# A change to a kernel

A Trainium2 kernel in raw Bass. Each change is traced through the code before it is run; then its result is given, and at the end why.

## The inputs

The reference program's inputs, by name, type and shape:

~~~text
x: float32 [8, 512, 256]
condB_tauraws: float32 [8]
cond_256: float32 [8, 64]
condB_bn2: float32 [8]
cond_1024: float32 [8, 256]
itok_B_0_2: int32 [8]
L0_cond_tau_ctx: float32 []
L0_cond_Wg: float32 [256, 512]
L0_cond_bg: float32 [256]
L0_cond_Wn1: float32 [64, 256]
L0_cond_bn1: float32 [64]
L0_cond_Wsoma: float32 [256, 256]
L0_cond_bsoma: float32 [256]
L0_cond_Wtemp: float32 [256, 256]
L0_cond_btemp: float32 [256]
L0_cond_Wout: float32 [256, 256]
L0_cond_gamma: float32 [256]
L0_cond_beta: float32 [256]
L1_cond_expert_wi: float32 [4, 256, 1024]
L1_cond_expert_wo: float32 [4, 1024, 256]
L1_cond_share_wi: float32 [3, 256, 1024]
L1_cond_share_wo: float32 [3, 1024, 256]
L1_cond_gate_vecs: float32 [3, 4]
L1_cond_gate_w1: float32 [1024, 256]
L1_cond_gate_w2: float32 [256, 4]
~~~

## The kernel

This version passes the check below. Parts that the changes do not touch are left out, as marked.

~~~python
from contextlib import ExitStack
import numpy as np
import concourse.bass as bass
from concourse import mybir
ALU = mybir.AluOpType
ACT = mybir.ActivationFunctionType
F32 = mybir.dt.float32
F32R = mybir.dt.float32r
I32 = mybir.dt.int32
AX_X = mybir.AxisListType.X
P = 128
B, T, E = 8, 512, 256
CT = E // P
D = 8
# ... lines 15 to 22 left out
UF = F // 2
UT = UF // P
UNITS = FFNS * F // UF
TPF = F // P
SLOTS = FFNS * TPF
LAG = 2
# ... lines 29 to 36 stand in the diff
PLAN_TENSOR = {
    0.5: ["mod_hidden"], 1.5: ["soma"], 2.5: ["mod", "gate_hidden"], 4.5: ["wgate"],
# ... lines 39 to 76 stand in the diff
TILE_RESTS = {2: 0, 3: 1, 26: 2, 27: 3, 33: 4, 34: 5, 44: 6, 45: 7}
# ... lines 78 to 83 stand in the diff
          "mix0", "mix1", "mix2", "mix3", "store"}
def later(count):
    return not isinstance(count, int) or count > 0
def final(f):
    return isinstance(f, int) and f == B - 1
class Period:
    def __init__(self, n, f, n_parity, f_parity, aux_before, plans=PLANS):
        self.n, self.f, self.n_parity, self.f_parity, self.plans = n, f, n_parity, f_parity, plans
# ... lines 92 to 97 left out
        self.aux = [{name: aux_before[m] + i for i, name in enumerate(order)} for m, order in enumerate(orders)]
# ... lines 99 to 104 left out
def build(nc, x, w_ctx, params, types_row, types_all, shared_wi, shared_wo, expert_wi, expert_wo,
# ... lines 106 to 109 left out
    with ExitStack() as ctx:
        def sb(name, shape, dt=F32):
            return ctx.enter_context(nc.sbuf_tensor(name, shape, dt))
        def sem(name):
            return ctx.enter_context(nc.semaphore(name))
        def sems(name, n):
            return [sem(f"{name}{i}") for i in range(n)]
# ... lines 117 to 119 left out
        wo = sb("wo", [P, 2, 2, UT * E], F32R)
# ... lines 121 to 123 left out
        wc_hi = sb("wc_hi", [P, W_ALL], F32R)
        wc_lo = sb("wc_lo", [P, W_ALL], F32R)
        gw1 = sb("gw1", [P, 8, E])
        par = sb("par", [P, C_ALL])
        types_sb = sb("types_sb", [1, B], I32)
        types_b = sb("types_b", [P, B], I32)
# ... lines 130 to 143 stand in the diff
        trace = sb("trace", [P, CT, T])
        modh = sb("modh", [P, T])
        modh_hi = sb("modh_hi", [P, T], F32R)
        modh_lo = sb("modh_lo", [P, T], F32R)
        mod = sb("mod", [D, T])
        modb = sb("modb", [P, 2, 2, T])
        normed = sb("normed", [P, TT, E])
        ident = sb("ident", [P, P])
        ones = sb("ones", [P, P])
        alpha = sb("alpha", [P, D + 1])
        blend_w = sb("blend_w", [P, CT, D])
# ... lines 155 to 175 left out
        ps_up = [ctx.enter_context(nc.psum_tensor(f"ps_up{i}", [P, T], F32)) for i in range(NU)]
        ps_down = [ctx.enter_context(nc.psum_tensor(f"ps_down{i}", [P, T], F32)) for i in range(CT)]
        ps_aux = [ctx.enter_context(nc.psum_tensor(f"ps_aux{i}", [P, T], F32)) for i in range(2)]
        par_loaded = sem("par_loaded")
        types_loaded = sem("types_loaded")
        wc_loaded = sems("wc_loaded", len(W_PARTS))
# ... lines 182 to 186 left out
        wc_hi_ready = sem("wc_hi_ready")
        wc_hi_last = sem("wc_hi_last")
        wc_ready = sems("wc_ready", len(W_PARTS))
# ... lines 190 to 198 left out
        ex_kept = sems("ex_kept", 2)
# ... lines 200 to 205 left out
        hid_ready = sem("hid_ready")
        down_done = sem("down_done")
        y_ready = sem("y_ready")
        experts_ready = sem("experts_ready")
        aux_ready = sems("aux_ready", 2)
        aux_free = sems("aux_free", 2)
# ... lines 212 to 220 stand in the diff
        modh_split = sem("modh_split")
        mod_ready = sem("mod_ready")
        mod_stored = sem("mod_stored")
        modb_loaded = sems("modb_loaded", 2)
        wgate_ready = sem("wgate_ready")
        gated_ready = sem("gated_ready")
        ema_in = sem("ema_in")
# ... lines 228 to 241 left out
        x2_ready = sem("x2_ready")
# ... lines 243 to 248 left out
        gate_soft = sem("gate_soft")
# ... lines 250 to 263 left out
        open_wgate = sem("open_wgate")
        open_wsig = sem("open_wsig")
# ... lines 266 to 268 left out
        open_modb = sems("open_modb", D // 2)
# ... lines 270 to 275 left out
        open_temp_split = sem("open_temp_split")
        open_tgate = sem("open_tgate")
        open_tsig = sem("open_tsig")
# ... lines 279 to 285 stand in the diff
        open_x1_done = sem("open_x1_done")
        open_out = sem("open_out")
        open_stats = sem("open_stats")
# ... lines 289 to 293 left out
        open_base = sem("open_base")
        open_x2_hi = sem("open_x2_hi")
        open_x2_split = sem("open_x2_split")
        def f32(ap):
            return ap.bitcast(F32)
# ... lines 299 to 301 left out
        wo_hi, wo_lo = wo[:, :, 0, :], wo[:, :, 1, :]
        select = gpart[0:D, :].rearrange("d (s p) -> d s p", s=OPEN_SPREAD)
# ... lines 304 to 312 stand in the diff
            return par[:, c + i:c + i + 1]
        def drive(eng, mixture, beside):
# ... lines 315 to 318 left out
            def run(b, parity, p, last):
                for k in range(SLOTS):
                    for s in p.steps(eng, k):
                        beside(s, k, p)
                    mixture(b, k, parity, last)
# ... lines 324 to 331 left out
            last = Period(None, B - 2, None, 0, [first.uses[m] + (B - 2) * uses[m] for m in range(2)])
# ... lines 333 to 344 left out
        def _(sp):
# ... lines 346 to 395 left out
            def load_wo(b, u):
                b, u, count, buf = unit_of(b, u)
                source = split_source(wo_kept, split_wo, b, u)
# ... lines 399 to 407 stand in the diff
                    if k == 0:
                        keep_wi(0)
# ... lines 410 to 457 left out
            sp.dma_start(mod_scratch, mod[:, :]).then_inc(mod_stored, 16)
            sp.wait_ge(mod_stored, 16)
            for i in range(len(W_PARTS)):
                sp.wait_ge(wc_ready[i], 1)
            for q in range(OPEN_SPREAD // 2, D // 2):
# ... lines 463 to 476 stand in the diff
            for c in range(CT):
                sp.wait_ge(last_stored[c], 16)
        @block.tensor
        def _(pe):
            def product(ps, w_hi, w_lo, x_hi, x_lo, start, stop):
                pe.matmul(ps, w_hi, x_hi, start=start, stop=False)
                pe.matmul(ps, w_hi, x_lo, start=False, stop=False)
                return pe.matmul(ps, w_lo, x_hi, start=False, stop=stop)
            def up(b, k, parity, tokens=slice(0, T), done=True):
                u, j = k // UT, k % UT
                if k == 0 and tokens.stop == T:
# ... lines 488 to 492 left out
                ps = ps_up[k % NU][:, tokens]
                for c in range(CT):
                    at = slice(c * UF + j * P, c * UF + (j + 1) * P)
                    mm = product(ps, wi_hi[:, u % 2, at], wi_lo[:, u % 2, at], x2_hi[:, parity, c, tokens],
# ... lines 497 to 499 left out
            def down(b, k):
# ... lines 501 to 507 left out
                for c in range(CT):
                    at = slice(j * E + c * P, j * E + (c + 1) * P)
# ... lines 510 to 513 left out
                    mm = product(ps_down[c][:, :], wo_hi[:, u % 2, at], wo_lo[:, u % 2, at], hid_hi[:, k % NU, :],
# ... lines 515 to 525 left out
            def modulation(ps):
                at = slice(W_N2, W_N2 + P)
                pe.matmul(ps, wc_hi[:, at], modh_hi[:, :], start=True, stop=False)
                return pe.matmul(ps, wc_hi[0:H1, at], modh_lo[0:H1, :], start=False, stop=True)
            def project(p, stage, terms):
                for m in range(CT):
                    if later(p.aux[m][stage]):
                        pe.wait_ge(aux_free[m], p.aux[m][stage])
                    for i, (w, xh, xl) in enumerate(terms):
# ... lines 535 to 540 stand in the diff
                c_terms = lambda w: [(w + c * E, ct_hi[:, c, :], ct_lo[:, c, :]) for c in range(CT)]
# ... lines 542 to 548 stand in the diff
                        at = slice(W_N1 + c * P, W_N1 + (c + 1) * P)
                        mm = product(ps_aux[0][:, :], wc_hi[:, at], wc_lo[:, at], xg_hi[:, c, :], xg_lo[:, c, :],
                                     c == 0, c == CT - 1)
                    mm.then_inc(aux_ready[0], 1)
                elif step == "mod":
                    pe.wait_ge(modh_split, n + 1)
                    if later(p.aux[1]["mod"]):
# ... lines 556 to 563 stand in the diff
                elif step == "out":
                    pe.wait_ge(sg_split, n)
                    for t in range(TT):
                        bank = t // 2
                        if t % 2 == 0:
                            if later(p.aux[bank]["out"]):
                                pe.wait_ge(aux_free[bank], p.aux[bank]["out"])
                        for c in range(CT):
                            tok = slice(t * P, (t + 1) * P)
                            at = slice(W_OUT + c * E, W_OUT + (c + 1) * E)
                            mm = product(ps_aux[bank][:, (t % 2) * E:(t % 2 + 1) * E], xg_hi[:, c, tok],
# ... lines 575 to 577 left out
                elif step == "turn":
                    pe.wait_ge(normed_ready, n)
                    for c in range(CT):
                        if later(p.aux[c]["turn"]):
                            pe.wait_ge(aux_free[c], p.aux[c]["turn"])
                        for t in range(TT):
                            mm = pe.transpose(ps_aux[c][:, t * P:(t + 1) * P], normed[:, t, c * P:(c + 1) * P], ident[:, :])
# ... lines 585 to 590 left out
            def context(ps, w, xh, xl, start, stop, m=0):
                at = slice(w + m * P, w + (m + 1) * P)
                return product(ps, wc_hi[:, at], wc_lo[:, at], xh, xl, start, stop)
# ... lines 594 to 596 left out
            def next_x_terms(bank, w, m):
                pe.wait_ge(open_x1_split, 1)
                pe.wait_ge(open_tsig, 2 + 2 * m)
                stride = P if w == W_N1 else E
                for c in range(CT):
                    mm = context(bank[:, :], w + c * stride, x2_hi[:, 1, c, :], x2_lo[:, 1, c, :], c == 0, c == CT - 1, m)
                return mm
            def opening():
                pe.wait_ge(consts_ready, 1)
                fill("x")
                pe.wait_ge(wc_ready[0], 1)
                pe.wait_ge(x_ready, 1)
                for c in range(CT):
                    mm = context(ps_up[0][:, :], W_N1 + c * P, xg_hi[:, c, :], xg_lo[:, c, :], c == 0, c == CT - 1)
# ... lines 611 to 627 stand in the diff
                    pe.matmul(ps_up[d][:, :], select[:, d, :], mod[:, :], start=True, stop=True).then_inc(open_spread, 1)
                pe.wait_ge(wc_ready[2], 1)
                for m in range(CT):
                    for c in range(CT):
                        mm = context(ps_up[2 + m][:, :], W_SOMA + c * E, xg_hi[:, c, :], xg_lo[:, c, :], c == 0,
                                     c == CT - 1, m)
                    mm.then_inc(open_soma, 1)
                for d in range(D - 1):
                    for c in range(CT):
                        at = d * CT + c
                        pe.wait_ge(open_diag, at + 1)
# ... lines 639 to 643 left out
                for m in range(CT):
                    for c in range(CT):
                        pe.wait_ge(open_temp_split, c + 1)
                        mm = context(ps_aux[m][:, :], W_TEMP + c * E, ct_hi[:, c, :], ct_lo[:, c, :], c == 0,
# ... lines 648 to 661 left out
                for h in range(2):
# ... lines 663 to 668 left out
                    for c in range(CT):
                        for t in range(2):
                            mm = pe.transpose(ps_up[2 + h][:, c * HALF + t * P:c * HALF + (t + 1) * P],
# ... lines 672 to 684 left out
            fill("mix", ps_aux[1])
            pe.wait_ge(experts_ready, B * 2)
            for at, i in enumerate(MIX_ORDER):
                pe.wait_ge(final_diag, at + 1)
                mm = pe.matmul(ps_aux[1][:, FINAL_OWN:T], final_gates[:, i * P:(i + 1) * P],
                               y[:, y_at(i, (B - 1) % 2), 1, FINAL_OWN:T], start=(at == 0), stop=(at == 3))
            mm.then_inc(final_sum, 1)
        @block.scalar
        def _(act):
# ... lines 694 to 700 stand in the diff
                    act.wait_ge(up_done, (u - 1) * UT)
                if u > 1:
                    act.wait_ge(wi_kept[u % 2], 16 * (u // 2))
                hi(wi_hi[:, u % 2, :], raw_wi[:, u % 2, :]).then_inc(wi_hi_ready, 1)
            def wo_round(u):
# ... lines 706 to 710 left out
                hi(wo_hi[:, u % 2, :], raw_wo[:, u % 2, :]).then_inc(wo_hi_ready, 1)
# ... lines 712 to 729 left out
            def mixture(b, k, parity, last):
# ... lines 731 to 734 left out
                elif not last:
# ... lines 736 to 740 left out
                    wi_round(m + 2)
                if b * SLOTS + k in TILE_ROUNDS:
# ... lines 743 to 756 stand in the diff
                        act.activation(soma[:, c, :], ps_aux[c][:, :], ACT.Gelu, bias=col(C_BSOMA, c))\
                            .then_inc(aux_free[c], 1)
                elif step == "mod_hidden":
                    act.wait_ge(aux_ready[0], p.aux[0]["mod_hidden"] + 1)
                    act.activation(modh[:, :], ps_aux[0][:, :], ACT.Gelu, bias=col(C_BN1)).then_inc(aux_free[0], 1)
                    act.wait_ge(aux_free[0], p.aux[0]["mod_hidden"] + 1)
                    hi(modh_hi[:, :], modh[:, :]).then_inc(modh_hi_ready, 1)
                elif step == "mod":
                    act.wait_ge(aux_ready[1], p.aux[1]["mod"] + 1)
                    act.activation(mod[:, :], ps_aux[1][0:D, :], ACT.Sigmoid, bias=par[0:D, C_BN2:C_BN2 + 1])\
# ... lines 767 to 777 stand in the diff
                    hi(both(ct_hi), both(temporal)).then_inc(temp_hi_ready, 1)
                elif step == "sg_hi":
                    act.wait_ge(sg_ready, (n - 1) * 2 + 2)
                    hi(both(xg_hi), both(gates)).then_inc(sg_hi_ready, 1)
                elif step == "ln_sqrt":
                    act.wait_ge(meanvar_ready, n)
                    act.activation(std[:, :], meanvar[:, :, 1], ACT.Sqrt, bias=eps[:, :]).then_inc(std_ready, 1)
                elif step == "turn":
                    if later((n - 1) * 16):
# ... lines 787 to 794 left out
                elif step == "gate_exp":
                    act.wait_ge(gate_max, f + 1)
                    act.activation(gsig[:, :], logits[:, :], ACT.Sigmoid, bias=gmax[:, :]).then_inc(gate_sig, 1)
            def fetch_table(function):
                act.activation(warmth[:, :], eps[:, :], function).then_inc(warm, 1)
            def opening():
                act.wait_ge(par_loaded, 16)
                act.activation(alpha[:, :], par[:, C_TAU:C_TAU + D + 1], ACT.Exp).then_inc(alpha_exp, 1)
                act.wait_ge(consts_ready, 1)
                for c in range(CT):
                    act.activation(blend_w[:, c, :], par[:, C_BLEND + c * D:C_BLEND + (c + 1) * D], ACT.Exp,
                                   bias=soft[:, c:c + 1], accum_out=soft[:, 2 + c:3 + c]).then_inc(alpha_exp, 1)
                for t in range(TYPES):
                    act.activation(pairs[:, t, :], par[:, C_GV + t * NE:C_GV + (t + 1) * NE], ACT.Exp,
# ... lines 809 to 821 stand in the diff
                hi(modh_hi[:, :], modh[:, :]).then_inc(modh_hi_ready, 1)
                act.wait_ge(warm, 1)
                fetch_table(ACT.Sigmoid)
                for c in range(CT):
                    if c == 1:
# ... lines 827 to 834 stand in the diff
                    for c in range(CT):
                        at = d * CT + c
                        act.activation(diag[:, at * P:(at + 1) * P], ident[:, :], ACT.Copy, scale=blend_w[:, c, d:d + 1])\
                            .then_inc(open_diag, 1)
                for c in range(CT):
                    act.wait_ge(open_soma, c + 1)
                    act.activation(soma[:, c, :], ps_up[2 + c][:, :], ACT.Gelu, bias=col(C_BSOMA, c))
# ... lines 842 to 849 stand in the diff
                    tile_round(j)
                for c in range(CT):
# ... lines 852 to 858 stand in the diff
                        act.activation(gates[:, c, half(h)], ps_aux[c][:, half(h)], ACT.Sigmoid, bias=col(C_BTEMP, c))\
                            .then_inc(open_tsig, 1)
                    for h in range(2):
                        act.wait_ge(open_sg, 2 * c + h + 1)
                        hi(xg_hi[:, c, half(h)], gates[:, c, half(h)]).then_inc(open_sg_hi, 1)
                act.wait_ge(warm, 3)
                fetch_table(ACT.Sqrt)
                def x2_round(h):
                    act.wait_ge(x2_ready, h + 1)
                    hi(x2_hi[:, 0, :, half(h)], x2[:, 0, :, half(h)]).then_inc(open_x2_hi, 1)
# ... lines 869 to 887 left out
            act.wait_ge(gate_soft, B * 6)
# ... lines 889 to 891 left out
        @block.vector
        def _(dve):
# ... lines 894 to 900 stand in the diff
                                         ALU.max, ALU.subtract).then_inc(hid_ready, 1)
            def wi_rest(u):
                dve.wait_ge(wi_hi_ready, u + 1)
                lo(wi_lo[:, u % 2, :], raw_wi[:, u % 2, :], wi_hi[:, u % 2, :]).then_inc(wi_ready, 1)
            def wo_rest(u):
                dve.wait_ge(wo_hi_ready, u + 1)
                lo(wo_lo[:, u % 2, :], raw_wo[:, u % 2, :], wo_hi[:, u % 2, :]).then_inc(wo_ready, 1)
            def tile_rest(j):
                dve.wait_ge(ex_hi_ready, j + 1)
                lo(ex[:, j % 2, 1, :].bitcast(F32R), ex[:, j % 2, 1, :], ex[:, j % 2, 0, :]).then_inc(ex_lo_ready, 1)
            def add_expert_b(b, tokens, done, tiles=range(CT)):
# ... lines 912 to 920 left out
            def shared_gate_part(b, parity):
                dve.wait_ge(y_ready, b * 8 + 6)
                for i, q in enumerate((2, 3, 4, 5, 6, 7)):
                    first = y[:, y_at(q // 2, parity), q % 2, 0:1]
                    if i == 0:
                        last = dve.tensor_scalar(gpart[:, :], gw1[:, q, :], first, None, ALU.mult)
# ... lines 927 to 949 left out
            def mix(f, parity, i):
                at = MIX_ORDER.index(i)
                if at == 0:
                    dve.wait_ge(gate_soft, f * 6 + 6)
                for c in range(CT):
                    if at:
                        dve.wait_ge(mixed, f * 8 + (2 * at - 1 + c))
                    dve.scalar_tensor_tensor(x2[:, parity, c, :], y[:, y_at(i, parity), c, :], g[:, i:i + 1], x2[:, parity, c, :],
                                             ALU.mult, ALU.add).then_inc(mixed, 1)
            def final_mix(parity):
                dve.wait_ge(gate_soft, (B - 1) * 6 + 6)
                dve.wait_ge(experts_ready, B * 2)
                for at, i in enumerate(MIX_ORDER):
                    for c, tokens in ((0, slice(0, T)), (1, slice(0, FINAL_OWN))):
                        if at:
                            dve.wait_ge(mixed, (B - 1) * 8 + (2 * at - 1 + c))
                        dve.scalar_tensor_tensor(x2[:, parity, c, tokens], y[:, y_at(i, parity), c, tokens], g[:, i:i + 1],
                                                 x2[:, parity, c, tokens], ALU.mult, ALU.add).then_inc(mixed, 1)
# ... lines 968 to 973 stand in the diff
                dve.wait_ge(ema_in, (n - 1) * (2 * D) + (2 * d + 1 + c))
                scan = dve.tensor_tensor_scan(trace_of(d)[:, c, :], alpha[:, d:d + 1].broadcast_to([P, T]), trace_of(d)[:, c, :],
                                              0.0, ALU.mult, ALU.add)
# ... lines 977 to 1003 stand in the diff
                        dve.wait_ge(gated_ready, n * 2 + 2)
                    if d % 2 == 0:
                        dve.wait_ge(modb_loaded[d // 2 % 2], (n - 1) * 32 + 16 * (d // 4 + 1))
                    for c in range(CT):
                        if d:
                            dve.wait_ge(ema_sum, (n - 1) * (2 * D) + (2 * d - 1 + c))
                        dve.scalar_tensor_tensor(trace_of(d)[:, c, :], modb[:, d // 2 % 2, d % 2, :], blend_w[:, c, d:d + 1],
                                                 gates[:, c, :], ALU.mult, ALU.mult).then_inc(ema_in, 1)
                    ema_scan(n, d, 0)
                elif step.startswith("ema_out"):
# ... lines 1014 to 1029 left out
                elif step == "ln_stats":
# ... lines 1031 to 1035 left out
                    for t in range(TT):
                        last = dve.bn_aggr(meanvar[:, t, :], stats[:, t, :])
                    last.then_inc(meanvar_ready, 1)
                elif step == "ln_norm":
# ... lines 1040 to 1042 left out
                    for t in range(TT):
                        last = dve.tensor_scalar(normed[:, t, :], ps_aux[t // 2][:, (t % 2) * E:(t % 2 + 1) * E],
                                                 meanvar[:, t, 0:1], rstd[:, t:t + 1], ALU.subtract, ALU.mult)
                        if t % 2 == 1:
                            last.then_inc(aux_free[t // 2], 1)
                    dve.wait_ge(aux_free[1], p.aux[1]["out"] + 1)
                    dve.nop().then_inc(normed_ready, 1)
# ... lines 1050 to 1056 stand in the diff
                    lo(both(x2_lo[:, p.n_parity, :, :]), both(x2[:, p.n_parity, :, :]),
                       both(x2_hi[:, p.n_parity, :, :])).then_inc(x2_split, 1)
                elif step == "gate_part":
# ... lines 1060 to 1063 left out
                    for i, q in ((6, 0), (7, 1)):
                        dve.wait_ge(gate_part, f * 8 + i)
                        dve.scalar_tensor_tensor(gpart[:, :], gw1[:, q, :], y[:, 0, q, 0:1], gpart[:, :], ALU.mult,
                                                 ALU.add).then_inc(gate_part, 1)
# ... lines 1068 to 1094 left out
                elif final(f):
                    if step == "mix0":
                        final_mix(p.f_parity)
                elif step in ("mix0", "mix1", "mix2", "mix3"):
                    mix(f, p.f_parity, int(step[-1]))
            done = [0]
            def step(ins):
                done[0] += 1
                ins.then_inc(consts_chain, 1)
            def sync():
                dve.wait_ge(consts_chain, done[0])
            def maxima_and_decays():
# ... lines 1107 to 1112 stand in the diff
                                       AX_X, ALU.max, negate=True))
                sync()
                step(dve.tensor_scalar(soft[:, 4:7], soft[:, 10:13], 10.0, None, ALU.mult))
# ... lines 1116 to 1118 left out
                step(dve.tensor_scalar(alpha[:, :], alpha[:, :], 1.0, None, ALU.add))
                sync()
                step(dve.reciprocal(alpha[:, :], alpha[:, :]))
# ... lines 1122 to 1167 left out
            def open_norm_in(h):
# ... lines 1169 to 1171 left out
                for t in range(2):
                    dve.wait_ge(open_stats, 2 * h + t + 1)
                    last = dve.bn_aggr(meanvar[:, 2 * h + t, :], stats[:, 2 * h + t, :])
                last.then_inc(open_meanvar, 1)
            def open_norm_out(h):
# ... lines 1177 to 1180 left out
                for t in range(2):
                    at = 2 * h + t
                    last = dve.tensor_scalar(normed[:, at, :], ps_up[h][:, t * E:(t + 1) * E], meanvar[:, at, 0:1],
                                             rstd[:, at:at + 1], ALU.subtract, ALU.mult)
                last.then_inc(open_normed, 1)
            def open_residual(h):
                dve.wait_ge(open_base, CT)
                dve.wait_ge(open_turn, h + 1)
                for c in range(CT):
                    last = dve.scalar_tensor_tensor(x2[:, 0, c, half(h)], ps_up[2 + h][:, c * HALF:(c + 1) * HALF],
                                                    col(C_GAMMA, c), x2[:, 0, c, half(h)], ALU.mult, ALU.add)
                last.then_inc(x2_ready, 1)
            def open_x2_lo(h):
                dve.wait_ge(open_x2_hi, h + 1)
# ... lines 1195 to 1228 stand in the diff
                    if d + 1 < D:
                        open_input(d + 1)
                    open_scan(d)
                total = open_traces[(D - 1) % len(open_traces)]
                for c in range(CT):
                    dve.wait_ge(open_trace, (D - 1) * CT + c + 1)
                    dve.wait_ge(open_sum, (D - 2) * CT + c + 1)
                    dve.wait_ge(blend_ready, CT)
                    dve.scalar_tensor_tensor(total[:, c, :], total[:, c, :], blend_w[:, c, D - 1:D], ps_down[c][:, :],
                                             ALU.mult, ALU.add).then_inc(open_temp, 1)
                for c in range(CT):
# ... lines 1240 to 1246 stand in the diff
                        dve.tensor_tensor(gates[:, c, half(h)], gates[:, c, half(h)], soma[:, c, half(h)], ALU.mult)\
                            .then_inc(open_sg, 1)
                    for h in range(2):
                        dve.wait_ge(open_sg_hi, 2 * c + h + 1)
                        lo(xg_lo[:, c, half(h)], gates[:, c, half(h)], xg_hi[:, c, half(h)]).then_inc(open_sg_split, 1)
# ... lines 1252 to 1351 left out
~~~

## The check

Each version is built for the chip and then run in the instruction-level simulator with its race detector on. The run must end, and the outputs must be finite and agree with the reference within bounds. A version can fail by a data race, a semaphore race, a deadlock, NaN or inf, wrong values, a read of memory that it has not written, or a refusal by the build. The simulator fills memory that was never written with NaN and refuses most reads of bytes that still belong to an earlier tile.

## Change 1, to the kernel above

~~~diff
--- before.py
+++ after.py
@@ -29,8 +29,8 @@
 NU = 4
 TT = T // P
 LN_EPS = 1e-5
-W_N1, W_N2, W_GATE, W_SOMA, W_TEMP, W_OUT, W_ALL = np.cumsum(
-    [0, CT * P, P, 2 * CT * E, CT * E, CT * E, CT * E]).tolist()
+W_N1, W_N2, W_GATE, W_SUM, W_SOMA, W_TEMP, W_OUT, W_ALL = np.cumsum(
+    [0, CT * P, P, CT * E, CT * E, CT * E, CT * E, CT * E]).tolist()
 W_PARTS = (slice(0, W_GATE), slice(W_GATE, W_SOMA), slice(W_SOMA, W_ALL))
 (C_BG, C_BSOMA, C_BTEMP, C_GAMMA, C_BETA, C_BN1, C_BN2, C_BLEND, C_TAU, C_GV, C_ALL) = np.cumsum(
     [0, CT, CT, CT, CT, CT, 1, 1, CT * D, D + 1, TYPES * NE]).tolist()
@@ -39,38 +39,39 @@
     25.5: ["tgate"], 28.5: ["out"], 32: ["turn"],
 }
 PLAN_SCALAR = {
-    1: ["mod_hidden"], 2: ["soma"], 3: ["mod"], 4: ["gate_exp"], 5: ["wgate"],
+    1: ["mod_hidden"], 2: ["soma"], 3: ["mod"], 4: ["gate_exp"], 5.5: ["wgate"],
     24.5: ["temp_hi"], 26: ["tgate"], 27: ["sg_hi"], 29.5: ["ln_sqrt"], 33: ["turn"], 34.5: ["x2_hi"],
-    36: ["next_x_hi"], 38.5: ["next_ctx_hi"],
+    36: ["next_x_hi"],
 }
 PLAN_VECTOR = {
     0.5: ["gate_part"], 1.5: ["mod_hidden_lo"], 3.5: ["gate_logits"],
-    4.5: ["gate_soft", "mix1", "mix2"], 5.5: ["mix3"], 6: ["gated"], 6.5: ["mix0"],
+    4.5: ["gate_soft", "mix1"], 5: ["wgate_scan"], 5.5: ["mix2", "mix3"], 6: ["gated"], 6.5: ["mix0"],
     24.5: ["temp_lo"], 26.5: ["sg"], 27: ["sg_lo"], 29: ["ln_stats"], 30: ["ln_norm"], 33.5: ["x2"], 35: ["x2_lo"],
-    36.5: ["next_x_lo"], 37: ["next_ctx_scan"], 39: ["next_ctx_lo"],
+    36.5: ["next_x_lo"],
 }
 for _d in range(D):
     PLAN_VECTOR[7.5 + 2 * _d] = [f"ema_in{_d}"]
     PLAN_VECTOR[8.5 + 2 * _d] = [f"ema_out{_d}"]
 PLAN_SYNC = {
-    3: ["mod"], 4: ["modb0", "modb1"], 8: ["store"], 10: ["modb2"], 14: ["modb3"], 34: ["next_x"],
+    3: ["mod"], 4: ["modb0", "modb1"], 8: ["store"], 10: ["modb2"], 14: ["modb3"], 20.5: ["next_x"],
 }
 PLANS = {"sync": PLAN_SYNC, "tensor": PLAN_TENSOR, "scalar": PLAN_SCALAR, "vector": PLAN_VECTOR, "gpsimd": {}}
 def from_slot(plan, first, head):
     return {**head, **{k: names for k, names in plan.items() if k >= first}}
 FIRST_PLANS = {
-    "sync": from_slot(PLAN_SYNC, 8, {1: ["mod"], 1.5: ["modb0", "modb1"]}),
-    "tensor": {0.5: ["mod"], 3.5: ["wgate"], 27: ["tgate"], 30: ["out"], 33.5: ["turn"]},
-    "scalar": {0: ["x_hi"], 0.5: ["mod"], 1.5: ["ctx_hi"], 4: ["wgate"], 25.5: ["temp_hi"], 27.5: ["tgate"], 28.5: ["sg_hi"],
-               31: ["ln_sqrt"], 34.5: ["turn"], 35.5: ["x2_hi"], 37: ["next_x_hi"], 39.5: ["next_ctx_hi"]},
-    "vector": {0: ["mod_hidden_lo"], 0.5: ["ctx_scan", "x_lo"], 2: ["ctx_lo"], 4.5: ["gated"],
+    "sync": {**from_slot(PLAN_SYNC, 8, {1: ["mod"], 1.5: ["modb0", "modb1"]}), 26.5: ["next_x"]},
+    "tensor": {0.5: ["mod"], 1.5: ["wgate"], 27: ["tgate"], 30: ["out"], 33.5: ["turn"]},
+    "scalar": {0.5: ["mod"], 2.5: ["wgate"], 25.5: ["temp_hi"], 27.5: ["tgate"], 28.5: ["sg_hi"],
+               31: ["ln_sqrt"], 34.5: ["turn"], 35.5: ["x2_hi"], 37: ["next_x_hi"]},
+    "vector": {0: ["mod_hidden_lo"], 2: ["wgate_scan"], 3: ["gated"],
                25.5: ["temp_lo"], 28: ["sg"], 28.5: ["sg_lo"], 30.5: ["ln_stats"], 31.5: ["ln_norm"], 35: ["x2"], 36: ["x2_lo"],
-               37.5: ["next_x_lo"], 38: ["next_ctx_scan"], 39.5: ["next_ctx_lo"]},
+               37.5: ["next_x_lo"]},
     "gpsimd": {},
 }
+EMA_FIRST = 4.5
 for _d in range(D):
-    FIRST_PLANS["vector"][5 + 2.5 * _d] = [f"ema_in{_d}"]
-    FIRST_PLANS["vector"][6 + 2.5 * _d] = [f"ema_out{_d}"]
+    FIRST_PLANS["vector"][EMA_FIRST + 2.5 * _d] = [f"ema_in{_d}"]
+    FIRST_PLANS["vector"][EMA_FIRST + 1 + 2.5 * _d] = [f"ema_out{_d}"]
 FILLERS = {"x": 20, "temp": 14, "out": 3, "normed1": 2, "x2": 7, "gate": 5, "mix": 20}
 OPEN_SPREAD = 2
 TILE_ROUNDS = {20: 2, 21: 3, 31: 4, 32: 5, 42: 6, 43: 7}
@@ -78,6 +79,7 @@
 GATE_PART_SLOT = 31
 MIX_ORDER = (1, 2, 3, 0)
 HALF = T // 2
+EDGE = 2
 FINAL_OWN = P
 AUX_BANKS = {"mod_hidden": (0,), "mod": (1,), "gate_hidden": (0,)}
 GATING = {"gate_hidden", "gate_logits", "gate_exp", "gate_part", "gate_soft",
@@ -130,14 +132,13 @@
         types_f = sb("types_f", [P, B])
         y = sb("y", [P, 5, CT, T])
         x2 = sb("x2", [P, 2, CT, T])
-        x2_hi = sb("x2_hi", [P, 2, CT, T], F32R)
-        x2_lo = sb("x2_lo", [P, 2, CT, T], F32R)
-        xt = sb("xt", [P, CT, T])
-        xg_hi = sb("xg_hi", [P, CT, T], F32R)
-        xg_lo = sb("xg_lo", [P, CT, T], F32R)
+        x2_hi_all = sb("x2_hi_all", [P, 2, CT, EDGE + T], F32R)
+        x2_lo_all = sb("x2_lo_all", [P, 2, CT, EDGE + T], F32R)
+        xt = [sb(f"xt{i}", [P, CT, T]) for i in range(2)]
+        xg_hi_all = sb("xg_hi_all", [P, CT, EDGE + T], F32R)
+        xg_lo_all = sb("xg_lo_all", [P, CT, EDGE + T], F32R)
         ct_hi = sb("ct_hi", [P, CT, T], F32R)
         ct_lo = sb("ct_lo", [P, CT, T], F32R)
-        ctxt = sb("ctxt", [P, CT, T])
         temporal = sb("temporal", [P, CT, T])
         soma = sb("soma", [P, CT, T])
         gates = sb("gates", [P, CT, T])
@@ -212,9 +213,6 @@
         x_loaded = sem("x_loaded")
         x_hi_ready = sem("x_hi_ready")
         x_ready = sem("x_ready")
-        ctx_ready = sem("ctx_ready")
-        ctx_hi_ready = sem("ctx_hi_ready")
-        ctx_split = sem("ctx_split")
         soma_ready = sem("soma_ready")
         modh_ready = sem("modh_ready")
         modh_hi_ready = sem("modh_hi_ready")
@@ -279,7 +277,8 @@
         open_sg = sem("open_sg")
         open_sg_hi = sem("open_sg_hi")
         open_sg_split = sem("open_sg_split")
-        open_x1 = sem("open_x1")
+        open_weights = sem("open_weights")
+        open_pre = sem("open_pre")
         open_x1_hi = sem("open_x1_hi")
         open_soma1 = sem("open_soma1")
         open_x1_split = sem("open_x1_split")
@@ -304,9 +303,13 @@
         raw_wc = y[:, :, :, :].rearrange("p i c t -> p (i c t)")
         open_modulation = y[:, 1:5, :, :]
         diag = gw1[:, :, :].rearrange("p k e -> p (k e)")
-        open_traces = [trace[:, :, :], temporal[:, :, :], x2[:, 0, :, :], x2[:, 1, :, :], ctxt[:, :, :],
-                       y[:, 0, :, :]]
+        open_traces = [trace[:, :, :], temporal[:, :, :], x2[:, 0, :, :], x2[:, 1, :, :], y[:, 0, :, :],
+                       y[:, 1, :, :]]
         final_gates = normed[:, :, :].rearrange("p t e -> p (t e)")
+        xg_hi, xg_lo = xg_hi_all[:, :, EDGE:EDGE + T], xg_lo_all[:, :, EDGE:EDGE + T]
+        x2_hi, x2_lo = x2_hi_all[:, :, :, EDGE:EDGE + T], x2_lo_all[:, :, :, EDGE:EDGE + T]
+        def x_of(n):
+            return xt[n % 2][:, :, :]
         def half(h):
             return slice(h * HALF, (h + 1) * HALF)
         def col(c, i=0):
@@ -399,9 +402,9 @@
                 sp.wait_ge(down_done, (count - 1) * UT)
                 sp.dma_start(f32(wo[:, buf, :, :]).rearrange("p s f -> p (s f)"), source).then_inc(wo_landed[buf], 16)
             def load_x(m):
-                if later(m * 2):
-                    sp.wait_ge(x2_ready, m * 2)
-                sp.dma_start(xt[:, :, :].rearrange("p c t -> p (c t)"), x[m]).then_inc(x_loaded, 16)
+                if m > 1:
+                    sp.wait_ge(x2_ready, (m - 1) * 2)
+                sp.dma_start(x_of(m).rearrange("p c t -> p (c t)"), x[m]).then_inc(x_loaded, 16)
             def mixture(b, k, parity, last):
                 m = k // 4
                 if b == 0:
@@ -463,14 +466,13 @@
                 sp.dma_start(open_modulation[:, q, :, :], mod_scratch[2 * q:2 * q + 2, :].partition_broadcast(P))\
                     .then_inc(open_modb[q], 16)
             load_raw_wo(1)
-            sp.dma_start(y[:, 1, :, :].rearrange("p c t -> p (c t)"), x[1]).then_inc(open_x1, 16)
+            load_x(1)
             sp.wait_ge(open_sum, (D - 1) * CT)
             sp.dma_start(gw1[:, :, :].rearrange("p k e -> p (k e)"), gate_w1).then_inc(gw1_loaded, 16)
             sp.dma_start(gw2[:, :, :].rearrange("p k e -> p (k e)"), gate_w2).then_inc(gw2_loaded, 16)
             sp.wait_ge(types_loaded, 32)
             load_raw_wi(2)
             load_raw_wo(2)
-            load_x(1)
             for _ in drive("sync", mixture, beside):
                 pass
             sp.wait_ge(out_stored, (B - 1) * 16)
@@ -535,6 +537,12 @@
                         at = slice(w + m * P, w + (m + 1) * P)
                         mm = product(ps_aux[m][:, :], wc_hi[:, at], wc_lo[:, at], xh, xl, i == 0, i == len(terms) - 1)
                     mm.then_inc(aux_ready[m], 1)
+            def gate_product(ps, m, xh, xl):
+                for i, (w, c, back) in enumerate(((W_SUM, 0, 0), (W_GATE, 0, 1), (W_GATE, 1, 1), (W_SUM, 1, 0))):
+                    at = slice(w + c * E + m * P, w + c * E + (m + 1) * P)
+                    tokens = slice(EDGE - back, EDGE - back + T)
+                    mm = product(ps[:, :], wc_hi[:, at], wc_lo[:, at], xh[:, c, tokens], xl[:, c, tokens], i == 0, i == 3)
+                return mm
             def beside(step, k, p):
                 n, f = p.n, p.f
                 x_terms = lambda w: [(w + c * E, xg_hi[:, c, :], xg_lo[:, c, :]) for c in range(CT)]
@@ -542,7 +550,7 @@
                 if step == "soma":
                     project(p, "soma", x_terms(W_SOMA))
                 elif step == "mod_hidden":
-                    pe.wait_ge(x_ready, n + 1)
+                    pe.wait_ge(x_ready, n)
                     if later(p.aux[0]["mod_hidden"]):
                         pe.wait_ge(aux_free[0], p.aux[0]["mod_hidden"])
                     for c in range(CT):
@@ -556,8 +564,11 @@
                         pe.wait_ge(aux_free[1], p.aux[1]["mod"])
                     modulation(ps_aux[1][:, :]).then_inc(aux_ready[1], 1)
                 elif step == "wgate":
-                    pe.wait_ge(ctx_split, n + 1)
-                    project(p, "wgate", x_terms(W_GATE) + c_terms(W_GATE + CT * E))
+                    xh, xl = (xg_hi_all, xg_lo_all) if n > 1 else (x2_hi_all[:, 1, :, :], x2_lo_all[:, 1, :, :])
+                    for m in range(CT):
+                        if later(p.aux[m]["wgate"]):
+                            pe.wait_ge(aux_free[m], p.aux[m]["wgate"])
+                        gate_product(ps_aux[m], m, xh, xl).then_inc(aux_ready[m], 1)
                 elif step == "tgate":
                     pe.wait_ge(temp_split, n)
                     project(p, "tgate", c_terms(W_TEMP))
@@ -611,17 +622,10 @@
                 mm.then_inc(open_hidden, 1)
                 pe.wait_ge(wc_ready[1], 1)
                 for m in range(CT):
-                    for c in range(CT):
-                        context(ps_aux[m][:, :], W_GATE + c * E, xg_hi[:, c, :], xg_lo[:, c, :], c == 0, False, m)
-                pe.wait_ge(ctx_split, 1)
-                for m in range(CT):
-                    if m == 1:
+                    gate_product(ps_aux[m], m, xg_hi_all, xg_lo_all).then_inc(open_wgate, 1)
+                    if m == 0:
                         pe.wait_ge(modh_split, 1)
                         modulation(ps_up[1][:, :]).then_inc(open_mod, 1)
-                    for c in range(CT):
-                        mm = context(ps_aux[m][:, :], W_GATE + (CT + c) * E, ct_hi[:, c, :], ct_lo[:, c, :], False,
-                                     c == CT - 1, m)
-                    mm.then_inc(open_wgate, 1)
                 pe.wait_ge(open_select, OPEN_SPREAD)
                 pe.wait_ge(mod_ready, 1)
                 for d in range(OPEN_SPREAD):
@@ -694,7 +698,7 @@
             def hi(out_ap, in_ap):
                 return act.activation(out_ap, in_ap, ACT.Copy)
             def both(t):
-                return t[:, :, :].rearrange("p c t -> p (c t)")
+                return t[:, :, :]
             def wi_round(u):
                 act.wait_ge(wi_loaded[u % 2], 16 * (u // 2 + 1))
                 if u > 1:
@@ -743,14 +747,9 @@
                     tile_round(TILE_ROUNDS[b * SLOTS + k])
             def beside(step, k, p):
                 n, f = p.n, p.f
-                if step in ("x_hi", "next_x_hi"):
-                    m = n + (step == "next_x_hi")
-                    act.wait_ge(x_loaded, m * 16 + 16)
-                    hi(both(xg_hi), both(xt)).then_inc(x_hi_ready, 1)
-                elif step in ("ctx_hi", "next_ctx_hi"):
-                    m = n + (step == "next_ctx_hi")
-                    act.wait_ge(ctx_ready, m * 2 + 2)
-                    hi(both(ct_hi), both(ctxt)).then_inc(ctx_hi_ready, 1)
+                if step == "next_x_hi":
+                    act.wait_ge(x_loaded, (n + 1) * 16 + 16)
+                    hi(both(xg_hi), both(x_of(n + 1))).then_inc(x_hi_ready, 1)
                 elif step == "soma":
                     for c in range(CT):
                         act.wait_ge(aux_ready[c], p.aux[c]["soma"] + 1)
@@ -767,11 +766,14 @@
                         .then_inc(aux_free[1], 1)
                     act.wait_ge(aux_free[1], p.aux[1]["mod"] + 1)
                     act.activation(mod[:, :], mod[:, :], ACT.Copy, bias=0.5).then_inc(mod_ready, 1)
-                elif step in ("wgate", "tgate"):
-                    bias = {"wgate": C_BG, "tgate": C_BTEMP}[step]
-                    for c in range(CT):
-                        act.wait_ge(aux_ready[c], p.aux[c][step] + 1)
-                        act.activation(gates[:, c, :], ps_aux[c][:, :], ACT.Sigmoid, bias=col(bias, c))\
+                elif step == "wgate":
+                    for c in range(CT):
+                        act.wait_ge(aux_free[c], p.aux[c]["wgate"] + 1)
+                        act.activation(gates[:, c, :], gates[:, c, :], ACT.Sigmoid, bias=col(C_BG, c)).then_inc(wgate_ready, 1)
+                elif step == "tgate":
+                    for c in range(CT):
+                        act.wait_ge(aux_ready[c], p.aux[c]["tgate"] + 1)
+                        act.activation(gates[:, c, :], ps_aux[c][:, :], ACT.Sigmoid, bias=col(C_BTEMP, c))\
                             .then_inc(aux_free[c], 1)
                 elif step == "temp_hi":
                     act.wait_ge(ema_sum, (n - 1) * (2 * D) + 2 * D)
@@ -809,13 +811,13 @@
                                    bias=soft[:, 4 + t:5 + t], scale=10.0, accum_out=soft[:, 7 + t:8 + t])\
                         .then_inc(alpha_exp, 1)
                 act.wait_ge(x_loaded, 16)
-                hi(both(xg_hi), both(xt)).then_inc(x_hi_ready, 1)
-                for i in range(2):
-                    act.wait_ge(wc_loaded[i], 16)
-                    hi(wc_hi[:, W_PARTS[i]], raw_wc[:, W_PARTS[i]]).then_inc(wc_hi_ready, 1)
+                hi(both(xg_hi), both(x_of(0))).then_inc(x_hi_ready, 1)
+                act.wait_ge(wc_loaded[0], 16)
+                hi(wc_hi[:, W_PARTS[0]], raw_wc[:, W_PARTS[0]]).then_inc(wc_hi_ready, 1)
                 fetch_table(ACT.Gelu)
-                act.wait_ge(ctx_ready, CT)
-                hi(both(ct_hi), both(ctxt)).then_inc(ctx_hi_ready, 1)
+                for i, at in enumerate((slice(W_SUM, W_SOMA), slice(W_GATE, W_SUM))):
+                    act.wait_ge(open_weights, i + 1)
+                    hi(wc_hi[:, at], raw_wc[:, at]).then_inc(wc_hi_ready, 1)
                 act.wait_ge(open_hidden, 1)
                 act.activation(modh[:, :], ps_up[0][:, :], ACT.Gelu, bias=col(C_BN1)).then_inc(open_modh, 1)
                 act.wait_ge(open_modh, 1)
@@ -827,8 +829,8 @@
                         act.wait_ge(open_mod, 1)
                         act.activation(mod[:, :], ps_up[1][0:D, :], ACT.Sigmoid, bias=par[0:D, C_BN2:C_BN2 + 1])\
                             .then_inc(mod_ready, 1)
-                    act.wait_ge(open_wgate, c + 1)
-                    act.activation(gates[:, c, :], ps_aux[c][:, :], ACT.Sigmoid, bias=col(C_BG, c)).then_inc(open_wsig, 1)
+                    act.wait_ge(open_pre, c + 1)
+                    act.activation(gates[:, c, :], gates[:, c, :], ACT.Sigmoid, bias=col(C_BG, c)).then_inc(open_wsig, 1)
                 act.wait_ge(blend_ready, CT)
                 act.wait_ge(ident_loaded, 16)
                 for d in range(D - 1):
@@ -842,8 +844,8 @@
                 act.wait_ge(warm, 2)
                 fetch_table(ACT.Sigmoid)
                 wi_round(0)
-                act.wait_ge(open_x1, 16)
-                hi(both(x2_hi[:, 1, :, :]), both(y[:, 1, :, :])).then_inc(open_x1_hi, 1)
+                act.wait_ge(x_loaded, 32)
+                hi(both(x2_hi[:, 1, :, :]), both(x_of(1))).then_inc(open_x1_hi, 1)
                 wo_round(0)
                 wi_round(1)
                 for j in range(2):
@@ -852,7 +854,7 @@
                     act.wait_ge(open_temp, c + 1)
                     hi(ct_hi[:, c, :], open_traces[(D - 1) % len(open_traces)][:, c, :]).then_inc(open_temp_hi, 1)
                 for c in range(CT):
-                    act.activation(x2[:, 0, c, :], xt[:, c, :], ACT.Identity, bias=col(C_BETA, c)).then_inc(open_base, 1)
+                    act.activation(x2[:, 0, c, :], x_of(0)[:, c, :], ACT.Identity, bias=col(C_BETA, c)).then_inc(open_base, 1)
                 for c in range(CT):
                     act.wait_ge(open_tgate, c + 1)
                     for h in range(2):
@@ -894,7 +896,7 @@
             def lo(out_ap, in_ap, hi_ap):
                 return dve.tensor_tensor(out_ap, in_ap, f32(hi_ap), ALU.subtract)
             def both(t):
-                return t[:, :, :].rearrange("p c t -> p (c t)")
+                return t[:, :, :]
             def relu_lo(b, k):
                 dve.wait_ge(hid_hi_ready, b * SLOTS + (k + 1))
                 dve.scalar_tensor_tensor(hid_lo[:, k % NU, :], ps_up[k % NU][:, :], 0.0, f32(hid_hi[:, k % NU, :]),
@@ -968,6 +970,9 @@
                 dve.wait_ge(final_sum, 1)
                 dve.tensor_tensor(x2[:, parity, 1, FINAL_OWN:T], ps_aux[1][:, FINAL_OWN:T], x2[:, parity, 1, FINAL_OWN:T],
                                   ALU.add).then_inc(final_added, 1)
+            def gate_scan(c):
+                return dve.tensor_tensor_scan(gates[:, c, :], alpha[:, D:D + 1].broadcast_to([P, T]), ps_aux[c][:, :], 0.0,
+                                              ALU.mult, ALU.add)
             def trace_of(d):
                 return trace if d else temporal
             def ema_scan(n, d, c):
@@ -977,27 +982,20 @@
                 scan.then_inc(ema_trace if d else ema_sum, 1)
             def beside(step, k, p):
                 n, f = p.n, p.f
-                if step in ("x_lo", "next_x_lo"):
-                    m = n + (step == "next_x_lo")
-                    dve.wait_ge(x_hi_ready, m + 1)
-                    lo(both(xg_lo), both(xt), both(xg_hi)).then_inc(x_ready, 1)
-                elif step in ("ctx_scan", "next_ctx_scan"):
-                    m = n + (step == "next_ctx_scan")
-                    dve.wait_ge(x_loaded, m * 16 + 16)
-                    for c in range(CT):
-                        dve.tensor_tensor_scan(ctxt[:, c, :], alpha[:, D:D + 1].broadcast_to([P, T]), xt[:, c, :], 0.0,
-                                               ALU.mult, ALU.add).then_inc(ctx_ready, 1)
-                elif step in ("ctx_lo", "next_ctx_lo"):
-                    m = n + (step == "next_ctx_lo")
-                    dve.wait_ge(ctx_hi_ready, m + 1)
-                    lo(both(ct_lo), both(ctxt), both(ct_hi)).then_inc(ctx_split, 1)
+                if step == "next_x_lo":
+                    dve.wait_ge(x_hi_ready, n + 1)
+                    lo(both(xg_lo), both(x_of(n + 1)), both(xg_hi)).then_inc(x_ready, 1)
+                elif step == "wgate_scan":
+                    for c in range(CT):
+                        dve.wait_ge(aux_ready[c], p.aux[c]["wgate"] + 1)
+                        gate_scan(c).then_inc(aux_free[c], 1)
                 elif step == "mod_hidden_lo":
                     dve.wait_ge(modh_hi_ready, n + 1)
                     lo(modh_lo[:, :], modh[:, :], modh_hi[:, :]).then_inc(modh_split, 1)
                 elif step == "gated":
                     for c in range(CT):
-                        dve.wait_ge(aux_free[c], p.aux[c]["wgate"] + 1)
-                        dve.tensor_tensor(gates[:, c, :], gates[:, c, :], xt[:, c, :], ALU.mult).then_inc(gated_ready, 1)
+                        dve.wait_ge(wgate_ready, (n - 1) * 2 + c + 1)
+                        dve.tensor_tensor(gates[:, c, :], gates[:, c, :], x_of(n)[:, c, :], ALU.mult).then_inc(gated_ready, 1)
                 elif step.startswith("ema_in"):
                     d = int(step[-1])
                     if d == 0:
@@ -1050,7 +1048,7 @@
                 elif step == "x2":
                     for c in range(CT):
                         dve.wait_ge(aux_free[c], p.aux[c]["turn"] + 1)
-                        dve.tensor_tensor(x2[:, p.n_parity, c, :], x2[:, p.n_parity, c, :], xt[:, c, :], ALU.add)\
+                        dve.tensor_tensor(x2[:, p.n_parity, c, :], x2[:, p.n_parity, c, :], x_of(n)[:, c, :], ALU.add)\
                             .then_inc(x2_ready, 1)
                 elif step == "x2_lo":
                     dve.wait_ge(x2_hi_ready, n)
@@ -1107,6 +1105,10 @@
                 dve.wait_ge(par_loaded, 16)
                 step(dve.memset(ones[:, :], 1.0))
                 step(dve.memset(eps[:, :], LN_EPS))
+                step(dve.memset(f32(xg_hi_all[:, :, 0:EDGE]), 0.0))
+                step(dve.memset(f32(xg_lo_all[:, :, 0:EDGE]), 0.0))
+                step(dve.memset(f32(x2_hi_all[:, 1, :, 0:EDGE]), 0.0))
+                step(dve.memset(f32(x2_lo_all[:, 1, :, 0:EDGE]), 0.0))
                 step(dve.tensor_reduce(soft[:, 0:2], par[:, C_BLEND:C_BLEND + CT * D].rearrange("p (c d) -> p c d", c=CT),
                                        AX_X, ALU.max, negate=True))
                 step(dve.tensor_reduce(soft[:, 10:13], par[:, C_GV:C_GV + TYPES * NE].rearrange("p (t e) -> p t e", t=TYPES),
@@ -1195,34 +1197,40 @@
                 return lo(x2_lo[:, 0, :, half(h)], x2[:, 0, :, half(h)], x2_hi[:, 0, :, half(h)])
             def opening():
                 maxima_and_decays()
-                dve.wait_ge(x_loaded, 16)
-                for c in range(CT):
-                    dve.tensor_tensor_scan(ctxt[:, c, :], alpha[:, D:D + 1].broadcast_to([P, T]), xt[:, c, :], 0.0,
-                                           ALU.mult, ALU.add).then_inc(ctx_ready, 1)
                 dve.wait_ge(x_hi_ready, 1)
-                lo(both(xg_lo), both(xt), both(xg_hi)).then_inc(x_ready, 1)
+                lo(both(xg_lo), both(x_of(0)), both(xg_hi)).then_inc(x_ready, 1)
+                dve.wait_ge(wc_loaded[1], 16)
+                to_x, to_ctx = slice(W_GATE, W_SUM), slice(W_SUM, W_SOMA)
+                dve.tensor_tensor(raw_wc[:, to_ctx], raw_wc[:, to_x], raw_wc[:, to_ctx], ALU.add).then_inc(open_weights, 1)
+                dve.tensor_scalar(raw_wc[:, to_x], raw_wc[:, to_x], alpha[:, D:D + 1], -1.0, ALU.mult, ALU.mult)\
+                    .then_inc(open_weights, 1)
                 dve.wait_ge(wc_hi_ready, 1)
                 lo(wc_lo[:, 0:W_N2], raw_wc[:, 0:W_N2], wc_hi[:, 0:W_N2])
                 at = slice(W_N2, W_N2 + P)
                 lo(wc_hi[H1:P, at], raw_wc[H1:P, at], wc_hi[H1:P, at]).then_inc(wc_ready[0], 1)
-                dve.wait_ge(wc_hi_ready, 2)
-                lo(wc_lo[:, W_PARTS[1]], raw_wc[:, W_PARTS[1]], wc_hi[:, W_PARTS[1]]).then_inc(wc_ready[1], 1)
-                dve.wait_ge(ctx_hi_ready, 1)
-                lo(both(ct_lo), both(ctxt), both(ct_hi)).then_inc(ctx_split, 1)
+                for i, at in enumerate((to_ctx, to_x)):
+                    dve.wait_ge(wc_hi_ready, 2 + i)
+                    last = lo(wc_lo[:, at], raw_wc[:, at], wc_hi[:, at])
+                last.then_inc(wc_ready[1], 1)
                 dve.wait_ge(modh_hi_ready, 1)
                 lo(modh_lo[:, :], modh[:, :], modh_hi[:, :]).then_inc(modh_split, 1)
-                dve.wait_ge(wc_loaded[2], 16)
-                dve.tensor_copy(wc_hi[:, W_PARTS[2]], raw_wc[:, W_PARTS[2]]).then_inc(wc_hi_last, 1)
-                dve.wait_ge(wc_hi_last, 1)
-                lo(wc_lo[:, W_PARTS[2]], raw_wc[:, W_PARTS[2]], wc_hi[:, W_PARTS[2]]).then_inc(wc_ready[2], 1)
                 dve.wait_ge(ident_loaded, 16)
                 for d in range(OPEN_SPREAD):
                     dve.tensor_scalar(select[:, d, :], ones[0:D, :], ident[0:D, d:d + 1], None, ALU.mult)\
                         .then_inc(open_select, 1)
                 blend_weights()
                 for c in range(CT):
+                    if c == 1:
+                        dve.wait_ge(wc_loaded[2], 16)
+                        dve.tensor_copy(wc_hi[:, W_PARTS[2]], raw_wc[:, W_PARTS[2]]).then_inc(wc_hi_last, 1)
+                    dve.wait_ge(open_wgate, c + 1)
+                    gate_scan(c).then_inc(open_pre, 1)
+                for c in range(CT):
                     dve.wait_ge(open_wsig, c + 1)
-                    dve.tensor_tensor(gates[:, c, :], gates[:, c, :], xt[:, c, :], ALU.mult).then_inc(gated_ready, 1)
+                    dve.tensor_tensor(gates[:, c, :], gates[:, c, :], x_of(0)[:, c, :], ALU.mult).then_inc(gated_ready, 1)
+                    if c == 0:
+                        dve.wait_ge(wc_hi_last, 1)
+                        lo(wc_lo[:, W_PARTS[2]], raw_wc[:, W_PARTS[2]], wc_hi[:, W_PARTS[2]]).then_inc(wc_ready[2], 1)
                 dve.wait_ge(gated_ready, CT)
                 open_input(0)
                 for d in range(D):
@@ -1240,7 +1248,7 @@
                     dve.wait_ge(open_temp_hi, c + 1)
                     lo(ct_lo[:, c, :], total[:, c, :], ct_hi[:, c, :]).then_inc(open_temp_split, 1)
                 dve.wait_ge(open_x1_hi, 1)
-                lo(x2_lo[:, 1, :, :], y[:, 1, :, :], x2_hi[:, 1, :, :]).then_inc(open_x1_split, 1)
+                lo(x2_lo[:, 1, :, :], x_of(1), x2_hi[:, 1, :, :]).then_inc(open_x1_split, 1)
                 for c in range(CT):
                     for h in range(2):
                         dve.wait_ge(open_tsig, 2 * c + h + 1)
~~~

### Trace

1. Hunks, in order.
- The column table splits W_GATE into W_GATE and W_SUM. The total stays 256+128+512·5 = 2944.
- The plans drop the x_hi, ctx and next_ctx steps, add `wgate_scan`, and move sync `next_x` from 34 to 20.5. FIRST_PLANS sync gains `26.5: ["next_x"]`.
- EDGE = 2 pads xg_hi/lo and x2_hi/lo. xt becomes a list of two, and ctxt goes.
- Three ctx semaphores and open_x1 go; open_weights and open_pre come.
- open_traces uses y[:,0] and y[:,1]. `x_of` is added, and `load_x` waits on (m-1)*2.
- SP opening: `load_x(1)` moves earlier and replaces the direct load into y[:,1].
- PE: `gate_product` on ps_aux, and mod_hidden waits for x_ready n.
- ACT: both(), next_x_hi, the wgate sigmoid in place in gates, and split conversion of wc part 1.
- DVE: gate_scan, edge memsets, weight combination, next_x_lo, gated on wgate_ready.

2. Algebra. With ctx_t = a·ctx_(t-1) + x_t and pre = A·x + C·ctx, pre_t − a·pre_(t-1) = (A+C)·x_t − a·A·x_(t-1). `tensor_tensor(raw_wc[:, to_ctx], raw_wc[:, to_x], raw_wc[:, to_ctx], ALU.add)` builds A+C before `tensor_scalar(... alpha[:, D:D+1], -1.0 ...)` turns A into −a·A. `gate_product` uses W_SUM with back 0 and W_GATE with back 1. The bias enters at the sigmoid, after the scan. The values agree.

3. Edge bytes. With back = 1, token 0 reads element EDGE−1 = 1. Are these bytes written? `memset(f32(xg_hi_all[:, :, 0:EDGE]), 0.0)` and its lo twin cover both c. The x2 pair covers parity 1, the only parity wgate reads. PE waits for `consts_ready`. Main writers start at element 2 and leave the pad alone. The shifted start is 4-byte aligned, which matches the element-size rule on the Trainium skill's SBUF page.

4. Weight conversion. DVE increments open_weights to 1 (sum) and 2 (scaled). ACT waits 1, then 2, and converts in that order, taking wc_hi_ready from 1 to 2 to 3. DVE waits `2 + i` = 2, 3 in the same order before the lo parts, and then increments wc_ready[1]. PE waits for wc_ready[1]. No wait is crossed.

5. Raw weights against traces. raw_wc spans elements 0..2943, thus y[:,0..2]. Traces 4 and 5 now write y[:,0] and y[:,1]. ACT finished its raw reads before wc_hi_ready 3, and DVE's own part 2 reads precede `open_input(0)`. The modulation DMAs q = 1..3 land in y[:,2..4] after all wc_ready waits. Slice y[:,1] is free of them, and x[1] no longer lands there.

6. Opening gate path. PE writes ps_aux[m] and increments open_wgate to m+1. DVE scans into gates after that and increments open_pre. ACT waits c+1, applies the sigmoid in place and increments open_wsig. DVE then multiplies by x_of(0). ACT issues mod between c = 0 and c = 1 on open_mod, which PE produces between the two gate products. modh_split, needed there, comes from DVE before it waits on open_wgate. No cycle is seen.

7. x counters in the intended scheme. x_ready: opening 1, n=1 `next_x_lo` 2, and n=2 mod_hidden waits 2. x_hi_ready likewise reaches 2 and DVE waits n+1 = 2. x_loaded should be 16 after x[0], 32 after x[1], 48 after x[2]; n=1 `next_x_hi` waits (1+1)*16+16 = 48.

8. Buffer reuse. load_x(2) refills xt[0] after x2_ready ≥ 2. `open_residual` raises that after open_base, so ACT's read of x_of(0) is done. A middle trip, n = 4, loads x[5] into xt[1] after x2_ready ≥ 8, which is the end of x2 for n = 3. The reuse wait fits.

9. How often does the first period issue `next_x`? `from_slot(plan, first, head)` returns every plan entry with `k >= first`. PLAN_SYNC now is {3, 4, 8, 10, 14, 20.5}, so `from_slot(PLAN_SYNC, 8, ...)` keeps 8, 10, 14 and 20.5: ["next_x"]. The outer dict adds 26.5: ["next_x"]. The keys differ, so nothing is overridden and both stay. Before the change the only entry was 34. The slot loop in `run` then runs the step at both places. The body of steps is left out; no printed line removes a repeated name.

10. Consequence. Both issues execute load_x(2): each waits only x2_ready ≥ 2, and each does `sp.dma_start(x_of(m)..., x[m]).then_inc(x_loaded, 16)` into xt[0]. The printed SP code waits for no x_loaded between slots 20.5 and 26.5; the first printed wait for 48 is ACT's at slot 37. The Trainium skill's DMA page says two DMAs through the same queue are not ordered and that the completion semaphore is the ordering available. Two writes of the same 4096 bytes per partition stand unordered.

11. Further along that fault. ACT's wait for 48 can be filled by either copy, or by a mixture of their per-engine increments, and `hi(both(xg_hi), both(x_of(2)))` is unordered with the second write. After n=1, x_loaded is 64 instead of 48. At n=2, `next_x_hi` waits (3)*16+16 = 64, already met, so the load of x[3] into xt[1] is unordered with its reader. The excess persists in every later period, possibly with stale values.

12. Other steady places. wgate: `wgate_scan` frees the bank, ACT waits aux_free at +1, and gated waits wgate_ready (n-1)*2+c+1. With n=1 that is 1 and 2, provided wgate_ready starts at 0 in the opening, which uses open_wsig instead. For n=1, PE reads x2_hi_all parity 1, written from x[1], and x2_hi overwrites it at 35.5, long after. `x_of(n)` and `n > 1` need integer n. The integer TILE_ROUNDS keys for b=1 suggest that, though the driving loop is left out.

13. Weighing. The gate algebra, pads and weight handoff hold. The duplicated `next_x` in the first period is met on every schedule: first as an unordered second write to xt[0], then as an ambiguous wait on x_loaded, then possibly as stale x. The memory conflict at slot 26.5 comes before the ambiguous wait at slot 37. The forecast is a data race, with the semaphore race the nearest alternative.

Verdict before the run: it fails with a data race (chance of passing: 8 in 100).

### Result

The version failed with a data race.

~~~text
RaceCondition: Single-core race (core 0)
WRITE(xt0) without proper synchronization with prior op WRITE(xt0) that updates x_loaded to 48, but this WRITE only waited on x_loaded >= 32. Both are SDMA packets (numbered per (queue, engine) ring, over the whole run, in the order their producers registered them): prior is packets on HWDGE queue of SP (qSPDynamicHW) engines 0,1,2,3,4,5,6,7,8,9,10,11,12,13,14,15 (#49 on engine 0); current is packets on HWDGE queue of SP (qSPDynamicHW) engines 0,1,2,3,4,5,6,7,8,9,10,11,12,13,14,15 (#56 on engine 0): same ring (engine 0), but no packet from #49 up to (not including) #56 carries DMB or WB, and a [cut]
Prior Instruction I-161 :  SP DMACopy wait:S[x2_ready]>=2 out=[dt.float32@xt0_set:[[1024, 128], [1, 1024]]] in=[dt.float32@in_x_set+262144:[[1024, 128], [1, 1024]]] queue=qSPDynamicHW mode=Copy oob_is_err=True cce_op=AluOpType.bypass single_packet=False ant_dge_precooked=True  update:S[x_loaded]+=16
Current Instruction I-189 :  SP DMACopy wait:S[x2_ready]>=2 out=[dt.float32@xt0_set:[[1024, 128], [1, 1024]]] in=[dt.float32@in_x_set+262144:[[1024, 128], [1, 1024]]] queue=qSPDynamicHW mode=Copy oob_is_err=True cce_op=AluOpType.bypass single_packet=False ant_dge_precooked=True  update:S[x_loaded]+=16
~~~

## Trying a fix

Step 9 found this fault, and step 10 the pair reported: I-161 and I-189 are the two `load_x(2)` copies, at 20.5 and 26.5. Both wait for `x2_ready` 2 and write `xt0`. One issue must go; the added 26.5 entry only repeats what `from_slot` already supplies.

~~~diff
--- before.py
+++ after.py
@@ -60,5 +60,5 @@
     return {**head, **{k: names for k, names in plan.items() if k >= first}}
 FIRST_PLANS = {
-    "sync": {**from_slot(PLAN_SYNC, 8, {1: ["mod"], 1.5: ["modb0", "modb1"]}), 26.5: ["next_x"]},
+    "sync": from_slot(PLAN_SYNC, 8, {1: ["mod"], 1.5: ["modb0", "modb1"]}),
     "tensor": {0.5: ["mod"], 1.5: ["wgate"], 27: ["tgate"], 30: ["out"], 33.5: ["turn"]},
     "scalar": {0.5: ["mod"], 2.5: ["wgate"], 25.5: ["temp_hi"], 27.5: ["tgate"], 28.5: ["sg_hi"],
~~~

One `load_x(2)` remains in the first period, so `x_loaded` goes 16, 32, 48 and ACT's waits match again. At 20.5 the opening has already raised `x2_ready` to 2, after the last reads of `xt0`. The next load follows ACT's wait for 48, likely through the next period's `mod` handoff on SP. The remaining risk is a later fault in the steady periods that the early stop hid; their printed counts agree. Chance of passing: 87 in 100.

The patched version passed the check.

The run confirms that dropping the 26.5 entry is enough for the check; the patched version was not run on a chip. It cures the fault: x[2] is loaded once and `x_loaded` matches its waits again. No order is added. It gives up the separate 26.5 slot for the first period's load, which now stays at 20.5. The forecast's `mod` handoff on SP rests partly on left-out lines.

## Why change 1 failed

The rule is in the message and on the Trainium skill's DMA page: a shared queue does not order two DMAs' writes; the order that a kernel's author has is a wait, direct or through another engine, on the full completion count of the first before the second is issued.

Before the change, `next_x` stood only at 34 in `PLAN_SYNC`, so `from_slot` produced it once in the first period and no second load of x[2] existed.

On a chip the reported pair writes identical bytes, so by itself it is harmless. The surplus 16 makes the n=2 wait for 64 satisfiable before x[3] lands, so a guard is lost. That load is issued many slots earlier, so wrong data is possible but not shown (not run).

The trace in hindsight. The forecast was right. Step 9 decided it by seeing that keys 20.5 and 26.5 both survive; step 10 named the pair of writes. Both steps hold. The result settles that the left-out steps body does not drop the repeat, and that nothing on SP had waited for 48 before the second load. The ambiguous wait and the surplus count of step 11 were not reported; the patched version has neither, since x[2] is loaded once. Step 12 guessed integer n from the `TILE_ROUNDS` keys, with the driving loop left out; step 3 rested on where `consts_ready` is raised, also left out.

To carry over. When a step moves to another slot in a schedule whose first period is derived from the base plan by a filter, expand the resulting dict and count how often each DMA step occurs, then compare its semaphore total with the waits.
